# A change to a kernel

A Trainium2 kernel in raw Bass. Each change is traced through the code before it is run; then its result is given, and at the end why.

## The kernel

This version passes the check below. Parts that the changes do not touch are left out, as marked.

~~~python
from contextlib import ExitStack
import numpy as np
import concourse.bass as bass
from concourse import mybir
ALU=mybir.AluOpType; ACT=mybir.ActivationFunctionType; AX=mybir.AxisListType
F32=mybir.dt.float32; I32=mybir.dt.int32; U32=mybir.dt.uint32; BF16=mybir.dt.bfloat16
P=128; D=64; M=16384; NT=M//P; EPS=1e-5
HALVES=[(0,slice(0,D)),(1,slice(D,P))]
GI=16
AI=32
T=256; C=64; NC=T//C; LANES=2; ITERS=64//2//LANES
DECAY=-0.6065306597126334
PE_STEPS="xg h0 proj glin vtok zz ss BKt At gtk bon G1 G2 L p2 x2 p4 x4 p8 x8 EE MKV E2 Z0 Z1 W W1T Sp0 O0 U1 Sp1 O1 U2 Sp2 O2 U3 O3 yT wo".split()
ACT_STEPS="h0s xs V th za sgt tw ta sq e1 e2 e3 lnk rn BKs Ats gts bons p2s p4s p8s EEs MKVs E2s Z0s W1Ts S1 S2 S3 Os osq lnv rstd yTs".split()
DVE_STEPS="oneh sg w cs cm a kq ssm kn A R b0 B t1 kp K rk g1 g2 l o d1 d2 d4 d8 Z1 W U1 U2 U3 mu oc var on gw gb bv ob og h".split()
# ... lines 16 to 19 left out
NE=262144; EC=NE//P
# ... lines 21 to 24 left out
ROW=24
# ... lines 26 to 29 left out
        self.ps=banks; self.pe=pe; self.act=act; self.dve=dve; self.first=first
# ... lines 31 to 33 left out
def network():
    steps=[("x",1<<b,1<<lv if lv<LOC else 0) for lv in range(1,LOC+1) for b in range(lv-1,-1,-1)]
    for j in range(1,XL+1):
        steps+=[("sign",j,0),("move",2*j-1,0)]+[("x",16<<b,0) for b in range(j-1,-1,-1)]
        steps+=[("move",2*j,0)]+[("x",1<<b,0) for b in range(LOC-1,-1,-1)]
    return steps
def prog(nc, x, embT_d, w1T_d, tb1_d, w2T_d, rows_d, proj_d, wv_d, ag_d, lora_d, bg_d, wo_d, cols_d,
         gam_d, wr_d, br_d, w1_d, b1_d, w2_d, b2_d, qkv_d, proj1_d, wg_d, att_d, lw1_d, lb1_d, lw2_d, lb2_d, fin_d, edges, out):
    with ExitStack() as ctx:
        sb=lambda n,s,d=F32: ctx.enter_context(nc.sbuf_tensor(n,s,d))
        pt=lambda n,s,d=F32: ctx.enter_context(nc.psum_tensor(n,s,d))
        sem=lambda n: ctx.enter_context(nc.semaphore(n))
# ... lines 46 to 52 stand in the diff
        def bump(off,end):
            at=[off]
            def take(shape,dt=F32):
                n=int(np.prod(shape)); n=n if dt!=BF16 else (n+1)//2
                v=arena[:,at[0]:at[0]+n]; at[0]+=n
                assert at[0]<=end,(at[0],end)
                if dt!=F32: v=v.bitcast(dt)
                if len(shape)==2: v=v.rearrange("p (a b) -> p a b",b=shape[1])
                if len(shape)==3: v=v.rearrange("p (a b c) -> p a b c",b=shape[1],c=shape[2])
                return v
            take.at=at
            return take
# ... lines 65 to 67 left out
        thr=sb("node_thresholds",[P,NT],I32); frow=sb("row_firsts_all",[P,P]); piv=sb("pivots",[P,RC//64]); prevk=sb("previous_row_last",[P,1])
        r1=sb("search_a",[P,NT]); r2=sb("search_b",[P,NT]); r3=sb("search_c",[P,NT]); idx1=sb("pivot_row_idx",[P,NT],I32); idx2=sb("key_block_idx",[P,NT],I32)
        endp=sb("end_pos",[P,NT]); startp=sb("start_pos",[P,NT]); none_=sb("no_edges",[P,NT]); sidx=sb("start_idx",[P,NT],I32); eidx=sb("end_idx",[P,NT],I32)
        zrow=sb("zero_word",[1,1]); rowk=sb("row_flags",[P,8]); rowi=sb("row_ints",[P,8],I32); fidx=sb("first_end_idx",[P,1],I32); didx=sb("first_dst_idx",[P,1],I32)
        sorting=bump(S0,TOTAL); K=[sorting([RC]),sorting([RC])]
        late=bump(A0,C0); gidx=late([RC],I32); cont=late([RC]); neg=late([RC]); nodeG=late([NT,ROW]); esf=late([NT,4])
        rowx=late([3,20]); crow=late([2,20]); fixr=late([ROW]); fixw=late([2,4]); dst0=late([ROW]); cT=late([5,P]); cM=late([P+1]); cS=late([P+1]); zfill=bump(11400,C0)([512])
        land2=bump(D0,TOTAL)([NT,32]); land3=bump(A0,C0)([NT,64]); same=bump(3*RC,C0)([RC])
        strm=bump(C0,D0); adx=strm([RC,4]); rch=strm([NB*CW,ROW]).rearrange("p (s c) f -> p s c f",s=NB)
        ee=strm([CW,4]); mm_=strm([CW+1,4]); xe=strm([2*CW,4]).rearrange("p (k c) f -> p k c f",k=2); carry=strm([2,ROW])
        s_ld=sem("edges_loaded"); s_const=sem("constants_ready"); s_v=sem("dve_step"); s_key=sem("keys_ready")
        s_sd=sem("sort_block_ready"); s_st=sem("sort_block_stored"); s_sl=sem("sort_block_loaded")
        s_ks=sem("keys_stored"); s_fr=sem("row_firsts_loaded"); s_i2=sem("search_indices_ready"); s_l2=sem("pivots_gathered"); s_l3=sem("blocks_gathered")
        s_eps=sem("end_positions_ready"); s_ep=sem("end_positions_stored"); s_epl=sem("start_positions_loaded"); s_zf=sem("zeros_for_terms_ready"); s_zs=sem("terms_zeroed")
        s_gi=sem("gather_indices_ready"); s_ads=sem("dst_terms_scattered"); s_adl=sem("dst_terms_loaded"); s_d0=sem("first_dst_gathered")
        s_gat=[sem(f"gathered_{k}") for k in range(NB)]; s_sum=sem("sums_ready"); s_sst=[sem(f"sums_stored_{k}") for k in range(NB)]
        s_xa=sem("exp_arguments_ready"); s_xd=sem("exp_done"); s_ct=sem("carry_ready"); s_cp=sem("carry_transposed"); s_ca=sem("carry_exp_arguments"); s_ce=sem("carry_exp_done")
        s_fg=sem("first_ends_gathered"); s_fw2=sem("first_ends_ready"); s_fs=sem("first_ends_scattered"); s_eg=[sem(f"ends_gathered_{g}") for g in range(NT//32)]
        s_na=sem("node_exp_arguments"); s_ne=sem("node_exp_done")
        front=bump(A0,S0)
# ... lines 88 to 93 left out
        tab=front([2,2*D]); tm=front([2,D]); tst=front([4])
        embT=front([256])[0:D]; w1T=front([D])[0:D]; w2T=front([D])[0:D]; tb1=front([1])[0:D]; hT=front([256])[0:D]
# ... lines 96 to 99 left out
        s_tv=sem("table_variance")
        early=bump(front.at[0],S0); dst_i=early([EC],I32); src_i=early([EC],I32)
        L=[]
        for l in range(LANES):
            B=Lane(PS[4*l:4*l+4],sem(f"pe_step_{l}"),sem(f"act_step_{l}"),sem(f"dve_step_{l}"),1); L.append(B)
            B.ld=sem(f"tokens_loaded_{l}"); B.tk=front([512],I32)
            B.oneh=front([2,512]); B.x=front([257]); B.h0=front([4,D]); B.th=front([T]); B.za=front([T])
            B.sg=front([2,T]); B.w=front([T]); B.a=front([T]); B.cs=front([T]); B.e1=front([T])
            B.e2=front([T]); B.e3=front([T]); B.kq=front([T]); B.kp=front([T])
# ... lines 109 to 115 left out
        s_w=sem("weights_loaded"); s_c=sem("masks_ready"); s_cb=sem("masks_copied"); s_prep=sem("weights_ready");
        s_t=sem("table_matmul"); s_ta=sem("table_act"); s_tt=sem("table_ready"); s_out=sem("out_stored"); s_z=sem("zeros_ready"); s_g=sem("pool_chain")
        col=lambda n: cols[:,COLS.index(n):COLS.index(n)+1]
        STEPS=dict(pe=PE_STEPS,act=ACT_STEPS,dve=DVE_STEPS)
        def mk(eng,me):
            def wait(l,i,*names):
                for e,st,sm in (("pe",PE_STEPS,L[l].pe),("act",ACT_STEPS,L[l].act),("dve",DVE_STEPS,L[l].dve)):
                    at=[st.index(nm.split(":")[1]) for nm in names if nm.split(":")[0]==e]
                    if at: eng.wait_ge(sm,i*len(st)+max(at)+(2 if e=="dve" else 1))
                if me=="pe": nc.tensor.ldweights(zero_b[:,:],tile_position=(0,0))
            return wait
        def c4(t): return t.rearrange("p (c t) -> p c t",c=4)
# ... lines 128 to 134 stand in the diff
        iot=sb("iota8",[P,8]); iot_i=sb("iota8_i",[P,8],I32); mk_i=sb("mask_iota",[P,2],I32); mkf=sb("mask_iota_f",[P,2])
        eps=sb("eps",[P,1])
        xn=bump(C0,D0)([NT,D])
        sq=bump(C0+8192,D0)([NT,D])
        lst=sb("ln_stat",[P,4,NT])
        s_la=sem("norm_to_act"); s_lb=sem("norm_from_act"); s_lc=sem("norm_log")
        def lanes(pref,n,banks,first=0):
            return [Lane(PS[l*banks:(l+1)*banks],sem(f"{pref}_pe_{l}"),sem(f"{pref}_act_{l}"),sem(f"{pref}_dve_{l}"),first) for l in range(n)]
        big=bump(A0,C0); xTa=big([NT//2,P])
        take=bump(C0+8192,D0)
        GC=NT//2; lgs=take([GC,8]); t8=take([GC,8]); q0=take([GC,8]); q1=take([GC,8]); lg2=take([GC,8])
        m1=take([GC]); m2=take([GC]); i1=take([GC]); dd0=take([GC]); w12=take([2,GC]); iom=take([8])
        wfa=take([NT+4,8]); gT=take([8,512])
# ... lines 148 to 158 stand in the diff
            B.PT=take([4,P]); B.mx=take([8]); B.rs=take([8]); B.o=take([D]); B.oT=take([P])
        GL=lanes("gat",2,4,first=1); take=bump(C0+8192,D0)
        for B in GL:
            B.xs=take([4,D]); B.xT=take([512]); B.tm=take([4,16])
        YL=lanes("ffn1",2,4,first=1); take=bump(D0,D0+5130)
        for B in YL:
            B.xT=take([512]); B.hT=take([2,512]); B.ys=take([2,512])
        s_xst=[sem("xT_stored_0"),sem("xT_stored_1")]; s_tst=[sem("table_stored_0"),sem("table_stored_1")]
        s_xld=[sem("xT_loaded_0"),sem("xT_loaded_1")]; s_yst=[[sem(f"y{q}_stored_{l}") for l in range(2)] for q in range(2)]
        s_fw=sem("layer0_weights_loaded"); s_w2=sem("layer1_weights_loaded"); s_one=sem("ones_rows_ready")
        def need(eng,B,steps,i,*names,gate=False):
            for e,sm in (("pe",B.pe),("act",B.act),("dve",B.dve)):
# ... lines 171 to 178 left out
        GT=32; NG=NT//GT
        fa_=bump(C0,C0+8192)
# ... lines 181 to 186 left out
        ends=bump(C0+8192+NB*CW*ROW+2048,D0)([NT,ROW])
        fy=bump(S0,TOTAL); yb=[fy([8,4*D]),fy([8,4*D])]
        s_th=sem("gate_difference_ready"); s_tw=sem("gate_tanh_ready"); s_yl=[sem("y_loaded_0"),sem("y_loaded_1")]; s_yu=sem("y_used"); s_fn=sem("tokens_ready"); s_fv=sem("final_variance"); s_fl=sem("final_log"); s_fr2=sem("final_rstd")
        s_fin=sem("final_rows_loaded"); s_ya=sem("y_added")
# ... lines 191 to 193 left out
        sums3=sums_d.rearrange("(p c) f -> p c f",p=P)
        x4=xTd.rearrange("(n p) t -> p n t",p=D); y4=yd.rearrange("(n p) (q f) -> p n q f",p=P,q=2)
        @block.sync
        def _(sp):
# ... lines 198 to 201 left out
            for q,(d,s) in enumerate([(embT[:,:],embT_d),(w1T[:,:],w1T_d),(w2T[:,:],w2T_d),(tb1[:,:],tb1_d),(rows[:,:,:],rows_d),
# ... lines 203 to 210 left out
                    sp.wait_ge(s_st,16*n)
                    sp.dma_start(K[1-k].rearrange("p (q l) -> p q l",l=16),sortx).then_inc(s_sl,16)
            sp.wait_ge(s_sd,2*XL+1)
            sp.dma_start(keys2,K[0]).then_inc(s_ks,16)
            sp.dma_start(piv_d,piv[:,:]).then_inc(s_ks,16)
            with nc.allow_non_contiguous_dma(reason="one word per row"):
                sp.dma_start(first_d.unsqueeze(1),piv[:,0:1]).then_inc(s_ks,16)
            sp.dma_start(ep_d[0:1].unsqueeze(0),zrow[:,:]).then_inc(s_ep,16)
            sp.wait_ge(s_ks,48)
            sp.dma_start(frow[:,:],first_d.unsqueeze(0).broadcast_to((P,P))).then_inc(s_fr,16)
            with nc.allow_non_contiguous_dma(reason="one word per row"):
                sp.dma_start(prevk[1:P,:],keys2[0:P-1,RC-1:RC]).then_inc(s_fr,16)
# ... lines 223 to 231 stand in the diff
            with nc.allow_non_contiguous_dma(reason="node order"):
                sp.dma_start(ep_d[1:M+1].rearrange("(t q) -> q t",q=P),endp[:,:]).then_inc(s_ep,16)
                sp.wait_ge(s_ep,32)
                sp.dma_start(startp[:,:],ep_d[0:M].rearrange("(t q) -> q t",q=P)).then_inc(s_epl,16)
            x4=xTd.rearrange("(n p) t -> p n t",p=D)
            t4=tbl.rearrange("(n p) f -> p n f",p=P)
            sp.wait_ge(s_zf,1)
            sp.dma_start(ad_e.rearrange("(p a b) f -> p a (b f)",p=P,a=16),zfill.unsqueeze(1).broadcast_to((P,16,512))).then_inc(s_zs,16)
            with sp.Fori(0,GI) as i:
                for l in range(2):
                    need(sp,GL[l],G_STEPS,i,"act:xTs")
                    sp.dma_start(x4[:,bass.ds(i*2+l,1),:],GL[l].xT[0:D].unsqueeze(1)).then_inc(s_xst[l],16)
# ... lines 244 to 247 left out
            def y_load(i):
                for l in range(2):
                    if i: need(sp,YL[l],Y_STEPS,i-1,"pe:h3")
                    sp.dma_start(YL[l].xT[0:D].unsqueeze(1),x4[:,i*2+l:i*2+l+1,:]).then_inc(s_xld[l],16)
# ... lines 252 to 257 left out
            sp.wait_ge(s_ads,16*NT)
            sp.dma_start(adx,ad_e.rearrange("(p c) f -> p c f",p=P)).then_inc(s_adl,16)
# ... lines 260 to 273 left out
            with sp.Fori(1,NT//16) as i:
                y_in(i,False)
            sp.wait_ge(s_fn,1)
            sp.dma_start(out.rearrange("(n p) f -> p n f",p=P), H[:,:,:]).then_inc(s_out,16)
            sp.wait_ge(s_out,16)
        @block.gpsimd
        def _(pool):
            G=nc.gpsimd; n=[0]
            def lk(ins):
                n[0]+=1; ins.then_inc(s_g,1); pool.wait_ge(s_g,n[0])
            lk(G.iota(rowp_i[:,:], pattern=[[0,1]], base=0, channel_multiplier=1))
            lk(G.iota(sgn_i[:,:], pattern=[[0,8]], base=0, channel_multiplier=1))
            lk(G.iota(thr[:,:], pattern=[[P,NT]], base=1, channel_multiplier=1))
            lk(G.memset(zrow[:,:],0.0)); lk(G.memset(prevk[:,:],0.0))
            G.memset(zero_b[:,:],0.0).then_inc(s_const,1)
            pool.wait_ge(s_const,1)
            lk(G.iota(iot_i[:,:],pattern=[[1,8]],base=0,channel_multiplier=0))
            lk(G.iota(mk_i[:,:],pattern=[[0,2]],base=0,channel_multiplier=1))
            G.memset(ones_f[:,:],1.0).then_inc(s_mc,1)
            pool.wait_ge(s_mc,1)
            lk(G.memset(raw[:,:,:],0.0))
            lk(G.memset(graw[:,:,:],0.0)); lk(G.memset(wo[:,:,:],0.0)); G.memset(lora[:,:,:],0.0).then_inc(s_z,1)
            pool.wait_ge(s_z,1)
            lk(G.iota(ip_i[:,:],pattern=[[P,2]],base=0,channel_multiplier=1))
            lk(G.memset(onesblk[:,:],0.0));
            lk(G.memset(flag[:,:],1.0))
            lk(G.memset(onesblk[0:D,0:D],1.0)); lk(G.memset(onesblk[D:P,D:P],1.0))
            lk(G.memset(flag.rearrange("p (c t) -> p c t",c=NC)[:,:,0:1],0.0))
            aff=lambda o,pat,mult,base,op: G.affine_select(out=o,in_=ones_f[0:o.shape[0],0:64] if len(o.shape)==2 and o.shape[1]==64 else ones_f[:,:],compare_op=op,fill=0.0,base=base,pattern=pat,channel_multiplier=mult)
# ... lines 303 to 306 left out
            lk(G.iota(jb_i[:,:],pattern=[[1,4],[0,16]],base=0,channel_multiplier=0))
            G.iota(pb_i[:,:],pattern=[[0,1]],base=0,channel_multiplier=1).then_inc(s_c,1)
# ... lines 309 to 311 left out
            G.memset(zfill,0.0).then_inc(s_zf,1)
            pool.wait_ge(s_i2,1)
            for t in range(NT):
                G.indirect_dma_start(out=land2[:,t,:],out_offset=None,in_=piv_d,in_offset=bass.IndirectOffsetOnAxis(ap=idx1[:,t:t+1],axis=0)).then_inc(s_l2,16)
            pool.wait_ge(s_i2,2)
            for t in range(NT):
                G.indirect_dma_start(out=land3[:,t,:],out_offset=None,in_=keysb,in_offset=bass.IndirectOffsetOnAxis(ap=idx2[:,t:t+1],axis=0)).then_inc(s_l3,16)
            pool.wait_ge(s_gi,1); pool.wait_ge(s_zs,16)
            for i in range(GI):
                for l in range(2):
                    need(pool,GL[l],G_STEPS,i,"dve:rd")
                    for t in range((i*2+l)*4,(i*2+l)*4+4):
                        G.indirect_dma_start(out=ad_e,out_offset=bass.IndirectOffsetOnAxis(ap=sidx[:,t:t+1],axis=0),
                            in_=nodeG[:,t,20:24],in_offset=None,bounds_check=NE-1,oob_is_err=False).then_inc(s_ads,16)
            ended(pool,GL,G_STEPS,GI)
            for l in range(2): pool.wait_ge(s_tst[l],16*GI)
            G.indirect_dma_start(out=dst0,out_offset=None,in_=tbl,in_offset=bass.IndirectOffsetOnAxis(ap=didx[:,0:1],axis=0)).then_inc(s_d0,16)
            for j in range(NCH):
                if j>=NB: pool.wait_ge(s_sst[j%NB],16*(j//NB))
                for c in range(CW):
                    G.indirect_dma_start(out=rch[:,j%NB,c,:],out_offset=None,in_=tbl,
                        in_offset=bass.IndirectOffsetOnAxis(ap=gidx[:,j*CW+c:j*CW+c+1],axis=0)).then_inc(s_gat[j%NB],16)
            for k in range(NB): pool.wait_ge(s_sst[k],16*len(range(k,NCH,NB)))
            G.indirect_dma_start(out=fixr,out_offset=None,in_=sums_d,in_offset=bass.IndirectOffsetOnAxis(ap=fidx[:,0:1],axis=0)).then_inc(s_fg,16)
            pool.wait_ge(s_fw2,1)
            G.indirect_dma_start(out=sums_d,out_offset=bass.IndirectOffsetOnAxis(ap=fidx[:,0:1],axis=0),in_=fixr,in_offset=None).then_inc(s_fs,16)
            pool.wait_ge(s_fs,16)
            for t in range(NT):
                G.indirect_dma_start(out=ends[:,t,:],out_offset=None,in_=sums_d,in_offset=bass.IndirectOffsetOnAxis(ap=eidx[:,t:t+1],axis=0)).then_inc(s_eg[t//GT],16)
        @block.tensor
        def _(pe):
            mm=lambda o,a,b,st=True,sp_=True: nc.tensor.matmul(o,a,b,start=st,stop=sp_,skip_group_check=True)
            ps0=L[0].ps
            pe.wait_ge(s_w,16*16)
            mm(ps0[0][0:D,0:256],w1T[:,:],embT[:,:]).then_inc(s_t,1)
            pe.wait_ge(s_ta,1)
            for v in range(2):
                r=mm(ps0[1][:,v*D:(v+1)*D],hT[:,v*P:(v+1)*P],w2T[:,:])
# ... lines 350 to 353 left out
            def it(i):
# ... lines 355 to 359 left out
                def xg(l,B,w):
                    w("dve:oneh")
                    for h,s in halves:
                        for v in range(2):
                            r=mm(B.ps[0][s,0:T],tab[:,v,0:D],B.oneh[:,v,h*T:(h+1)*T],v==0,v==1)
                    return r
                step(xg)
                def h0(l,B,w):
                    for t in range(4):
                        for v in range(2):
                            r=mm(B.ps[1][:,t*D:(t+1)*D],B.oneh[:,v,t*P:(t+1)*P],tab[:,v,D:2*D],v==0,v==1)
                    return r
                step(h0)
                def proj(l,B,w):
                    w("act:xs")
                    for q in range(4):
                        o=B.ps[q//2][:,(q%2)*T:(q%2+1)*T]
                        mm(o,wx[:,q,:],B.x[:,1:257],True,False); r=mm(o,ws[:,q,:],B.x[:,0:256],False,True)
                    return r
                step(proj)
                def glin(l,B,w):
                    for h,s in halves:
                        o=B.ps[2][:,h*T:(h+1)*T]
                        mm(o,gx[:,h,:],B.x[:,1:257],True,False); r=mm(o,gsf[:,h,:],B.x[:,0:256],False,True)
                    return r
                step(glin)
                def vtok(l,B,w):
                    for c in range(4):
                        for h,s in halves:
                            o=B.ps[3][s,c*D:(c+1)*D]
                            mm(o,B.x[s,1+c*D:1+c*D+D],vx[s,:],True,False); r=mm(o,B.x[s,c*D:c*D+D],vs[s,:],False,True)
                    return r
                step(vtok)
                def zz(l,B,w):
                    w("act:th","act:za")
                    mm(B.ps[1][:,0:T],lora[:,0,:],B.th[:,:]); return mm(B.ps[1][:,T:2*T],lora[:,1,:],B.za[:,:])
                step(zz)
                def ss(l,B,w):
                    w("act:sq","act:sgt")
                    return mm(B.ps[2][:,0:T],onesblk[:,:],B.sq[:,:])
                step(ss)
                def each(o,a,b,l,B):
                    for c in range(4):
                        for h,s in halves:
                            r=mm(o(c)[s],a(c)[s],b(c)[s])
# ... lines 405 to 414 left out
                def gtk(l,B,w):
                    w("dve:sg","dve:ssm")
                    for c in range(4):
                        for h,s in halves:
                            r=mm(B.ps[2][s,T+c*D:T+(c+1)*D],B.sg[:,h,c*D:(c+1)*D],bg[:,:])
                    return r
                step(gtk)
                def bon(l,B,w):
                    w("dve:rk","act:Ats")
                    for c in range(4):
                        for h,s in halves:
                            r=mm(B.ps[3][s,T+c:T+c+1],B.rk[s,c*D:(c+1)*D],col("r_k")[s])
# ... lines 427 to 496 left out
                for c in range(4):
                    if c:
                        def U(l,B,w):
                            w("act:W1Ts",f"act:S{c}")
                            for h,s in halves: r=mm(B.ps[2][s,c*D:(c+1)*D],B.W1T[s,c,:],B.S[s,c,:])
                            return r
                        step(U)
                    if c<3:
                        def Sp(l,B,w):
                            if c: w(f"dve:U{c}")
                            for h,s in halves:
                                o=B.ps[1][s,c*D:(c+1)*D]
                                mm(o,B.BK[s,0,c,:],uu(B,c)[s],True,False)
                                r=mm(o,B.BK[s,1,c,:],B.V[s,c,:],False,c==0)
                                if c: r=mm(o,idh[s],B.S[s,c,:],False,True)
                            return r
                        step(Sp)
                    def Oc(l,B,w):
                        if c==3: w("dve:U3")
                        for h,s in halves:
                            o=B.ps[3][s,c*D:(c+1)*D]
                            mm(o,B.g1[s,c,1,:],uu(B,c)[s],True,False)
                            r=mm(o,B.g2[s,c,1,:],B.V[s,c,:],False,c==0)
                            if c: r=mm(o,B.AR[s,c,1,:],B.S[s,c,:],False,True)
# ... lines 521 to 526 left out
                def wof(l,B,w):
                    w("act:yTs")
                    for t in range(2):
                        r=mm(B.ps[0][:,T+t*P:T+(t+1)*P],B.yT[:,t*P:(t+1)*P],wo[:,:,:].rearrange("p h d -> p (h d)"))
# ... lines 531 to 536 left out
            pe.wait_ge(s_mc,1); pe.wait_ge(s_fw,16*10)
            def turned(g):
# ... lines 539 to 541 left out
                r.then_inc(s_xt,1)
            def logits(g):
                pe.wait_ge(s_xs,g+1)
                for u in range(4):
                    for l,s in HALVES: r=mm(PS[(2,6)[g//8]+l][:,(4*(g%8)+u)*8:(4*(g%8)+u+1)*8],xTa[s,4*g+u,:],fwr[s,:])
                r.then_inc(s_lg,1)
            turned(0)
            for g in range(1,NK+1):
                if g<NK: turned(g)
                logits(g-1)
            for b in range(8):
                pe.wait_ge(s_gw,b//4+1)
                if b>=4: pe.wait_ge(s_ws,b-3)
                for k in range(4):
                    for u in range(4):
                        t=8*(2*b+k//2)+2*u+k%2
                        r=mm(PS[(4,5,0,1)[b%4]][32*k:32*k+32,u*P:(u+1)*P],wfa[:,t:t+4,:].rearrange("p a b -> p (a b)"),ident[:,:])
                r.then_inc(s_wt,1)
            pe.wait_ge(s_ws,8); pe.wait_ge(s_xs,NK)
            LAST=8*NK
            def hidden(l,n):
# ... lines 563 to 588 stand in the diff
                    for B in AL:
                        need(pe,B,A_STEPS,i,*names)
                        fn(B).then_inc(B.pe,1)
                def xT(B):
                    pe.wait_ge(B.dve,i*len(A_STEPS["dve"])+1)
                    return mm(B.ps[0][0:D,0:P],B.xs,ident[:,:])
                step(xT,"act:xs")
                def qkv(B):
                    for h,s in HALVES:
                        w=slice(h*D,(h+1)*D)
                        mm(B.ps[0][s,P:P+D],aw[0:D+1,0:D],B.xT[0:D+1,w])
                        mm(B.ps[0][s,P+D:2*P],aw[0:D+1,D:2*D],B.xT[0:D+1,w])
                        for _,s2 in HALVES: r=mm(B.ps[0][s2,2*P+h*D:2*P+(h+1)*D],B.xT[0:D+1,w],aw[0:D+1,2*D:3*D])
                    return r
                step(qkv,"act:xTs")
                step(lambda B: mm(B.ps[1][:,:],B.Q,B.K.rearrange("p h j -> p (h j)")),"act:q","dve:kb")
                def PT(B):
                    for g in range(4): r=mm(B.ps[1][:,g*P:(g+1)*P],B.E[:,2*g:2*g+2,:].rearrange("p a b -> p (a b)"),ident[:,:])
                    return r
                step(PT,"act:ex","dve:sb")
                def pv(B):
                    for h,s in HALVES:
                        for g in range(4):
                            r=mm(B.ps[0][s,384+g*16:384+(g+1)*16],B.PT[:,g,h*D:(h+1)*D],B.V[:,h,g*16:(g+1)*16])
                    return r
                step(pv,"act:PTs","dve:vb")
                step(lambda B: mm(B.ps[0][0:D,0:P],B.o,ident[:,:]),"dve:on")
                step(lambda B: mm(B.ps[0][:,448:512],B.oT[0:D+1],ap[0:D+1]),"act:oTs")
            ended(pe,AL,A_STEPS,AI)
            with pe.Fori(0,GI) as i:
# ... lines 619 to 622 left out
                def xT(B):
                    for t in range(4): r=mm(B.ps[0][0:D,t*P:(t+1)*P],B.xs[:,t,:],ident[:,:])
                    return r
                step(xT,"act:xs")
                def hg(B):
                    for t in range(4): r=mm(B.ps[1][:,t*16:(t+1)*16],B.xT[0:D,t*P:(t+1)*P],gw[0:D])
# ... lines 629 to 631 left out
            with pe.Fori(0,GI) as i:
                def h(e,B): return mm(B.ps[e%2][:,:],lw1[0:D,e,:],B.xT[0:D])
                def y(e,B):
                    for t in range(4): r=mm(four(B.ps[2+e//2][:,:])[:,t,(e%2)*D:(e%2+1)*D],B.hT[:,e%2,t*P:(t+1)*P],lw2[:,e,:])
                    return r
                for k,e in [("h",0),("h",1),("y",0),("h",2),("y",1),("h",3),("y",2),("y",3)]:
                    for l,B in enumerate(YL):
# ... lines 639 to 652 left out
        def _(act):
            A=nc.scalar
            act.wait_ge(s_t,1)
            A.activation(hT[:,:],L[0].ps[0][0:D,0:256],ACT.Relu,bias=tb1[:,0:1]).then_inc(s_ta,1)
# ... lines 657 to 664 left out
            for l in range(LANES): act.dma_start(L[l].tk[:,:],xr[l:l+1,:].broadcast_to((P,512))).then_inc(L[l].ld,16)
            def it(i):
# ... lines 667 to 671 left out
                for l in range(LANES):
                    wait(l,i,"dve:oneh")
                    act.dma_start(L[l].tk[:,:],xr[bass.ds((i+1)*LANES+l,1),:].broadcast_to((P,512))).then_inc(L[l].ld,16)
# ... lines 675 to 679 left out
                step(lambda B:A.activation(B.w[:,:],B.ps[1][:,0:T],ACT.Tanh,scale=0.5,bias=col("b_w2")),"pe:zz")
                step(lambda B:A.activation(B.a[:,:],B.ps[1][:,T:2*T],ACT.Tanh,scale=0.5,bias=col("b_a2")),"pe:zz")
                step(lambda B:A.activation(B.sq[:,:],B.ps[0][:,T:2*T],ACT.Square,scale=col("k_k")),"pe:proj")
                step(lambda B:A.activation(B.e1[:,:],B.cs[:,:],ACT.Exp),"dve:cs")
                step(lambda B:A.activation(B.e2[:,:],B.cm[:,:],ACT.Exp),"dve:cm")
                step(lambda B:A.activation(B.e3[:,:],B.cs[:,:],ACT.Exp,scale=-1.0),"dve:cs")
                step(lambda B:A.activation(B.rn[:,:],B.b0[:,:],ACT.Ln,scale=float(2**30)),"dve:ssm")
                step(lambda B:A.activation(B.rn[:,:],B.rn[:,:],ACT.Exp,scale=-0.5,bias=lnb[:,0:1]),"act:lnk")
# ... lines 688 to 703 left out
                step(lambda B:A.activation(B.st[:,:,2],B.st[:,:,1],ACT.Ln,scale=1.0/D,bias=lnb[:,1:2]),"dve:var")
# ... lines 705 to 711 left out
            def norm_act(k):
                for c in range(2):
# ... lines 714 to 717 left out
                    A.activation(lst[:,2,h],lst[:,1,h],ACT.Ln,scale=1.0/D,bias=eps[:,0:1]).then_inc(s_lc,1)
                    act.wait_ge(s_lc,nl[0]//2)
                    A.activation(lst[:,3,h],lst[:,2,h],ACT.Exp,scale=-0.5).then_inc(s_lb,1)
            norm_act(0); norm_act(1)
            act.wait_ge(s_fw,16*10)
            for g in range(NK):
                act.wait_ge(s_xt,g+1)
                A.activation(xTa[:,4*g:4*g+4,:].rearrange("p u t -> p (u t)"),PS[g%2][:,:],ACT.Identity,scale=fgam[:,0:1],bias=fgam[:,1:2]).then_inc(s_xs,1)
            for c in range(2):
                act.wait_ge(s_gd,c+1)
                A.activation(dd0,dd0,ACT.Tanh,scale=0.5).then_inc(s_gt,1)
                for b in range(4*c,4*c+4):
                    act.wait_ge(s_wt,b+1)
                    A.copy(gT[:,b,:],PS[(4,5,0,1)[b%4]][:,:]).then_inc(s_ws,1)
# ... lines 732 to 740 stand in the diff
                def step(fn,*names):
                    for l,B in enumerate(AL):
                        need(act,B,A_STEPS,i,*names)
                        fn(B,l).then_inc(B.act,1)
                def xs(B,l):
                    return A.copy(B.xs.unsqueeze(1),xn[:,bass.ds(i*4+l,1),:])
                step(xs)
                step(lambda B,l:A.copy(B.xT[0:D],B.ps[0][0:D,0:P]),"pe:xT")
                def q(B,l):
                    A.copy(B.Q[0:D,0:D],B.ps[0][0:D,P:P+D]); return A.copy(B.Q[D:P,D:P],B.ps[0][D:P,P:P+D])
                step(q,"pe:qkv")
                step(lambda B,l:A.activation(B.E,B.E,ACT.Exp,scale=8**-0.5),"dve:sb")
# ... lines 753 to 756 left out
            def gat(i,first):
                def step(fn,*names):
                    for l,B in enumerate(GL):
# ... lines 760 to 773 left out
            for j in range(NCH):
                for i in range(FPC*j,min(FPC*j+FPC,GI)):
                    for u in range(4):
                        for B in YL:
                            need(act,B,Y_STEPS,i,f"pe:h{u}")
                            A.activation(B.hT[:,u%2,:],B.ps[u%2][:,:],ACT.Gelu,bias=lb1[:,u:u+1]).then_inc(B.act,1)
# ... lines 780 to 785 left out
            for g in range(NG):
# ... lines 787 to 790 left out
                A.activation(F.st[:,2,:],F.st[:,1,:],ACT.Ln,scale=1.0/16,bias=eps[:,0:1]).then_inc(s_fl,1)
# ... lines 792 to 796 left out
        def _(dve):
# ... lines 798 to 830 left out
            for q,m in enumerate(["mr","mk","mw","ma"]):
# ... lines 832 to 840 left out
            bc=lambda r: rows[:,r,:].unsqueeze(1).broadcast_to((P,2,D))
            h0=tab[:,:,D:2*D]; xl=tab[:,:,0:D]
            lk(V.tensor_tensor(h0,L[0].ps[1][:,0:2*D].rearrange("p (v d) -> p v d",v=2),bc(0),ALU.add))
            def norm(dst,k):
                lk(V.tensor_reduce(tst[:,2:4],h0,AX.X,ALU.add))
                lk(V.tensor_scalar(tst[:,2:4],tst[:,2:4],1.0/D,None,ALU.mult))
                lk(V.tensor_tensor(dst,h0,tst[:,2:4].unsqueeze(2).broadcast_to((P,2,D)),ALU.subtract))
                lk(V.tensor_tensor(tm[:,:,:],dst,dst,ALU.mult))
                lk(V.tensor_reduce(tst[:,2:4],tm[:,:,:],AX.X,ALU.add))
                V.tensor_scalar(tst[:,2:4],tst[:,2:4],1.0/D,EPS,ALU.mult,ALU.add).then_inc(s_tv,1)
                dve.wait_ge(s_ta,3+2*k)
                lk(V.tensor_tensor(dst,dst,tst[:,0:2].unsqueeze(2).broadcast_to((P,2,D)),ALU.mult))
# ... lines 853 to 860 left out
            r4=lambda t,k: t.unsqueeze(1).broadcast_to((P,4)+tuple(t.shape[1:]))
            s4=lambda t: t.unsqueeze(2).broadcast_to((P,4,D))
            NET=network(); at=[0]; hold=[0.0]; src=[0]; PASS=8
            thf=thr[:,:].bitcast(F32)
            def exchange(d,up):
                x,y=K[src[0]],K[1-src[0]]
# ... lines 867 to 876 left out
            def below(t0,n,w,keys,c,out):
                lk(V.tensor_tensor(c,keys,thf[:,t0:t0+n].unsqueeze(2).broadcast_to((P,n,w)),ALU.is_lt))
                lk(V.tensor_reduce(out[:,t0:t0+n],c,AX.X,ALU.add))
            def sort_step():
                k=at[0]; at[0]+=1
                if k<len(NET):
                    kind,d,up=NET[k]
                    if kind=="x":
                        if NET[k-1][0]=="move": dve.wait_ge(s_sl,16*NET[k-1][1])
                        exchange(d,up); src[0]=1-src[0]
                    elif kind=="sign":
                        lk(V.tensor_scalar(K[1-src[0]],K[src[0]],sgm[:,d:d+1],None,ALU.mult)); src[0]=1-src[0]
                    else:
                        assert src[0]==merge_at((d+1)//2,(d+1)%2)
                        V.tensor_copy(rowbase[:,:],rowp_f[:,:]).then_inc(s_sd,1)
                        src[0]=1-src[0]
                elif k==len(NET):
                    assert src[0]==0
                    lk(V.tensor_copy(piv[:,:],K[0].rearrange("p (j k) -> p j k",k=64)[:,:,0]))
                    V.tensor_copy(rowbase[:,:],rowp_f[:,:]).then_inc(s_sd,1)
                elif k<=len(NET)+PASS:
                    t=(k-len(NET)-1)*NT//PASS; n=NT//PASS
                    dve.wait_ge(s_fr,32)
                    below(t,n,P,frow[:,:].unsqueeze(1).broadcast_to((P,n,P)),K[1].rearrange("p (t w) -> p t w",w=P),r1)
# ... lines 901 to 913 left out
            def it(i):
# ... lines 915 to 931 left out
                step(lambda B,l:V.scalar_tensor_tensor(out=B.AR[:,:,0,:],in0=c4(B.kq),scalar=-1.0,in1=c4(B.e2),op0=ALU.mult,op1=ALU.mult),"dve:kn","act:e2")
# ... lines 933 to 955 left out
                step(oc,"dve:mu")
# ... lines 957 to 965 left out
                step(lambda B,l:V.tensor_tensor(H[:,bass.ds((i*LANES+l)*4,4),:].rearrange("p (h t) d -> p h t d",t=2),B.ps[0][:,T:2*T].rearrange("p (t h d) -> p h t d",t=2,h=2),B.h0[:,:,:].rearrange("p (h t) d -> p h t d",t=2),ALU.add),"pe:wo","act:h0s")
# ... lines 967 to 975 left out
            def norm(src,dst,each=None):
                for c in range(2):
                    h=slice(c*D,(c+1)*D); row=lambda k: lst[:,k,h].unsqueeze(2).broadcast_to((P,D,D))
                    lk(V.tensor_reduce(lst[:,0,h],src[:,h,:],AX.X,ALU.add))
                    V.scalar_tensor_tensor(out=dst[:,h,:],in0=row(0),scalar=-1.0/D,in1=src[:,h,:],op0=ALU.mult,op1=ALU.add).then_inc(s_la,1)
# ... lines 981 to 983 left out
                    last=V.tensor_tensor(dst[:,h,:],dst[:,h,:],row(3),ALU.mult)
                    if each is None: lk(last)
                    else: last.then_inc(each,1); dve.wait_ge(each,c+1)
            norm(H[:,:,:],xn)
            b4=lambda t: t.unsqueeze(1).broadcast_to((P,4)+tuple(t.shape[1:]))
            norm(xn,xn,s_xn)
            V.tensor_scalar(iom,iot[:,:],-8.0,None,ALU.add)
            V.memset(wfa[:,NT:NT+4,:],0.0)
            V.tensor_copy(i2[0:D],ident[0:D,0:D]); V.tensor_copy(i2[D:P],ident[D:P,D:P])
            dve.wait_ge(s_fw,16*10)
            g8=lambda t: t.unsqueeze(2).broadcast_to((P,GC,8)); r8=lambda t: t.unsqueeze(1).broadcast_to((P,GC,8))
            for c in range(2):
                dve.wait_ge(s_lg,8*c+8)
                for l in range(2): last=V.tensor_tensor(lgs.rearrange("p (v l) e -> p v l e",l=2)[:,:,l,:],PS[(2,6)[c]+l][:,0:256].rearrange("p (t e) -> p t e",e=8),fbr.unsqueeze(1).broadcast_to((P,GC//2,8)),ALU.add)
                lk(last)
                for lv,m,q in ((lgs,m1,q0),(lg2,m2,q1)):
                    lk(V.tensor_reduce(m,lv,AX.X,ALU.max))
                    lk(V.tensor_tensor(t8,lv,g8(m),ALU.is_equal))
                    lk(V.tensor_tensor(t8,t8,r8(iom),ALU.mult))
                    lk(V.tensor_reduce(i1,t8,AX.X,ALU.min))
                    lk(V.tensor_tensor(q,r8(iom),g8(i1),ALU.is_equal))
                    if q is q0: lk(V.scalar_tensor_tensor(out=lg2,in0=q,scalar=-BIG,in1=lgs,op0=ALU.mult,op1=ALU.add))
                V.tensor_tensor(dd0,m1,m2,ALU.subtract).then_inc(s_gd,1)
                dve.wait_ge(s_gt,c+1)
                V.tensor_scalar(w12[:,0,:],dd0,0.5,0.5,ALU.mult,ALU.add)
                lk(V.tensor_scalar(w12[:,1,:],dd0,-0.5,0.5,ALU.mult,ALU.add))
                V.tensor_tensor(q0,q0,g8(w12[:,0,:]),ALU.mult)
# ... lines 1011 to 1041 stand in the diff
            lk(V.tensor_scalar(mk_i[:,0:1],mk_i[:,0:1],6,None,ALU.logical_shift_right))
            lk(V.tensor_copy(mkf[:,:],mk_i[:,:]))
            V.tensor_scalar(hmask,iot[:,:],mkf[:,1:2],None,ALU.is_equal)
            V.tensor_scalar(vmask,iot[:,0:2],mkf[:,0:1],None,ALU.is_equal)
            for B in AL:
                V.memset(B.xT[D:D+1],1.0); V.memset(B.oT[D:D+1],1.0)
                V.memset(B.Q[0:D,D:P],0.0); V.memset(B.Q[D:P,0:D],0.0).then_inc(B.dve,1)
            for B in AL: dve.wait_ge(B.dve,1)
            dve.wait_ge(s_w2,16*8)
            h8=lambda t: t.unsqueeze(2).broadcast_to((P,8,D))
            sc=lambda B: B.ps[1][:,:].rearrange("p (h j) -> p h j",h=8)
            def prepare(i):
                ki=K[0].bitcast(I32); kd=K[1].bitcast(I32)
                if i==13:
                    dve.wait_ge(s_l2,16*NT)
                    below(0,NT,32,land2,land2,r2)
# ... lines 1058 to 1061 left out
                if i==24:
                    dve.wait_ge(s_l3,16*NT)
                    below(0,NT,64,land3,land3,r3)
# ... lines 1065 to 1097 left out
            for i in range(AI):
                prepare(i)
                def step(fn,*names):
                    for l,B in enumerate(AL):
                        need(dve,B,A_STEPS,i,*names)
                        fn(B,l).then_inc(B.dve,1)
                step(lambda B,l:V.tensor_tensor(B.K,B.ps[0][:,P+D:2*P].unsqueeze(1).broadcast_to((P,8,D)),h8(hmask),ALU.mult),"act:q")
                def vb(B,l):
                    v=lambda t: t.rearrange("p (g e d) -> p g e d",g=8,e=2)
                    return V.tensor_tensor(v(B.V.rearrange("p w f -> p (w f)")),v(B.ps[0][:,2*P:3*P]),vmask.unsqueeze(1).unsqueeze(3).broadcast_to((P,8,2,8)),ALU.mult)
# ... lines 1108 to 1112 left out
                step(lambda B,l:V.tensor_tensor(B.o.rearrange("p (h d) -> p h d",h=8),B.ps[0][:,384:448].rearrange("p (h d) -> p h d",h=8),B.rs.unsqueeze(2).broadcast_to((P,8,8)),ALU.mult),"pe:pv","dve:rc")
                def hh(B,l):
                    v=H[:,bass.ds(i*4+l,1),:]
                    return V.tensor_tensor(v,v,B.ps[0][:,448:512].unsqueeze(1),ALU.add)
                step(hh,"pe:pj")
            ended(dve,AL,A_STEPS,AI)
            norm(H[:,:,:],xn)
            for B in GL: V.memset(B.tm,0.0).then_inc(B.dve,1)
            with dve.Fori(0,GI) as i:
                def step(fn,*names):
                    for l,B in enumerate(GL):
# ... lines 1124 to 1126 left out
                for k,(m,r_) in enumerate((("hgs","ms"),("hgs","md"))):
                    step(lambda B,l:V.tensor_tensor(B.tm,nodeG[:,bass.ds((i*2+l)*4,4),0:16],b4(gatt[:,k,:]),ALU.mult),"act:hgs",*(["dve:rs"] if k else []))
                    step(lambda B,l:V.tensor_reduce(nodeG[:,bass.ds((i*2+l)*4,4),16+4*k:20+4*k],B.tm.rearrange("p t (g e) -> p t g e",g=4),AX.X,ALU.add),f"dve:{r_}")
# ... lines 1130 to 1135 left out
            def bias1(i):
                for q in range(2):
                    for l,B in enumerate(YL):
# ... lines 1139 to 1143 left out
            for j in range(NCH):
# ... lines 1145 to 1160 left out
                lk(V.tensor_tensor(xe[:,0],mm_[:,0:CW,:],neg[:,cs].unsqueeze(2).broadcast_to((P,CW,4)),ALU.add))
# ... lines 1162 to 1166 left out
                lk(V.tensor_tensor(h4,h4,xe[:,1].unsqueeze(3).broadcast_to((P,CW,4,4)),ALU.mult))
# ... lines 1168 to 1174 left out
            V.tensor_copy(rowx[:,1,0:16].rearrange("p (g e) -> p g e",e=4),cr[:,20:24].unsqueeze(2).broadcast_to((P,4,4)))
            V.tensor_copy(rowx[:,1,16:20],cr[:,20:24])
            V.tensor_copy(rowx[:,2,:],rowk[:,6:7].broadcast_to((P,20))).then_inc(s_ct,1)
# ... lines 1178 to 1196 left out
            f4=lambda t: t.rearrange("p (g e) -> p g e",e=4); w4=lambda k: fixw[:,k,:].unsqueeze(2).broadcast_to((P,4,4))
# ... lines 1198 to 1203 left out
            for g in range(NG):
                F=FS[g%2]; ts=slice(g*GT,(g+1)*GT)
                E=ends[:,ts,:]; G4=nodeG[:,ts,:]
                g4=lambda t: t.rearrange("p n (g e) -> p n g e",g=4); x4_=lambda t: t.unsqueeze(3).broadcast_to((P,GT,4,4))
                r16=lambda k: fin[:,k,:].unsqueeze(1).broadcast_to((P,GT,16)); c16=lambda k: F.st[:,k,:].unsqueeze(2).broadcast_to((P,GT,16))
                e4=lambda t: t.unsqueeze(2).broadcast_to((P,GT,4))
# ... lines 1210 to 1244 left out
                for k in range(2): last=V.tensor_tensor(F.q4[:,k],iot[:,0:4].unsqueeze(1).broadcast_to((P,GT,4)),e4(F.mf2[:,:,k]),ALU.is_equal)
# ... lines 1246 to 1250 left out
                for u in range(GT//8):
                    k=g*(GT//8)+u; b=k%2
                    dve.wait_ge(s_yl[b],16*(k//2)+16)
                    V.tensor_tensor(ey(yt),ey(yb[b]),F.wf4[:,u*8:u*8+8,:].unsqueeze(3).broadcast_to((P,8,4,D)),ALU.mult).then_inc(s_yu,1)
# ... lines 1255 to 1257 left out
                    v=H[:,k*8:k*8+8,:]
# ... lines 1259 to 1261 left out
def kernel(**q):
# ... lines 1263 to 1269 left out
    rep=lambda v: _np.broadcast_to(v,(128,)+v.shape)
# ... lines 1271 to 1292 left out
~~~

## The check

Each version is built for the chip and then run in the instruction-level simulator with its race detector on. The run must end, and the outputs must be finite and agree with the reference within bounds. A version can fail by a data race, a semaphore race, a deadlock, NaN or inf, wrong values, a read of memory that it has not written, or a refusal by the build. The simulator fills memory that was never written with NaN and refuses most reads of bytes that still belong to an earlier tile.

## Change 1, to the kernel above

~~~diff
--- before.py
+++ after.py
@@ -46,7 +46,7 @@
         dram=lambda n,s,d=F32: nc.dram_tensor(n,s,d,kind="Internal").ap()
         xTd=dram("xT_d",(32*D,512)); tbl=dram("node_table",(M,ROW)); yd=dram("expert_out",(M,4*D))
         keys_d=dram("sorted_keys",(NE,)); sort_d=dram("sort_exchange",(NE,)); piv_d=dram("row_pivots",(P,RC//64)); first_d=dram("row_firsts",(P,))
-        ep_d=dram("end_positions",(M+1,)); ad_e=dram("edge_dst_terms",(NE,4)); sums_d=dram("sums_sorted",(NE,ROW))
+        ep_d=dram("end_positions",(M+1,)); gd=dram("expert_gates",(4,8,8,512)); ad_e=dram("edge_dst_terms",(NE,4)); sums_d=dram("sums_sorted",(NE,ROW))
         H=sb("h_res",[P,NT,D]); ident=sb("ident",[P,P]); ones_f=sb("ones_f",[P,P])
         A0=0; C0=12164; D0=31620; TOTAL=42300; S0=TOTAL-2*RC
         arena=sb("arena",[P,TOTAL])
@@ -128,7 +128,7 @@
         halves=HALVES
         s_mc=sem("layer_masks_ready")
         con=bump(D0+4400,S0)
-        fgam=con([2]); fwr=con([8]); fbr=con([8]); fw1=con([8,P]); fb1=con([8]); fw2=con([8,D]); fb2=con([D]); i2=con([D])
+        fgam=con([2]); fwr=con([8]); fbr=con([8]); fw1=con([8,P]); fb1=con([8]); fw2=con([8,D]); fb2=[con([4]),con([4])]; i2=con([D])
         con2=bump(D0+5130,S0)
         aw=con2([3*D]); ap=con2([D]); hmask=con2([8]); vmask=con2([2])
         gw=con2([16]); gatt=con2([2,16]); lw1=con2([4,P]); lb1=con2([4]); lw2=con2([4,D]); lb2=con2([4,D])
@@ -148,11 +148,13 @@
         FL=[]
         for l in range(2):
             B=Lane(PS[4*l:4*l+4],None,None,None,0); FL.append(B)
-            B.hT=big([2,512]); B.tm=take([2,512]); B.acc=take([512])
-            B.h,B.y=(sem(f"ffn0_{n}_{l}") for n in ("hidden","expert_out"))
-            B.ge,B.mu,B.ad=(sem(f"ffn0_{n}_{l}") for n in ("gelu","gated","added"))
+            B.hT=big([2,512]); B.acc=take([2,512]); B.tm=(take,big)[l]([2,512])
+            B.G=bump(C0+4096*l,C0+4096*l+4096)([2,4,512])
+            B.h,B.y,B.bk=(sem(f"ffn0_{n}_{l}") for n in ("hidden","expert_out","turned_back"))
+            B.ge,B.mu,B.ad,B.ha=(sem(f"ffn0_{n}_{l}") for n in ("gelu","gated","added","result_added"))
+            B.gl=[sem(f"ffn0_gates_loaded_{l}{b}") for b in range(2)]
         s_xn=sem("ffn0_norm_half"); s_xt=sem("ffn0_turned"); s_xs=sem("ffn0_turned_copied"); s_lg=sem("ffn0_logits"); s_gd=sem("ffn0_gate_difference"); s_gt=sem("ffn0_gate_tanh")
-        s_gw=sem("ffn0_gates"); s_wt=sem("ffn0_gates_turned"); s_ws=sem("ffn0_gates_copied"); NK=NT//8
+        s_gw=sem("ffn0_gates"); s_wt=sem("ffn0_gates_turned"); s_ws=sem("ffn0_gates_copied"); s_gst=[sem(f"ffn0_gates_stored_{c}") for c in range(2)]; NK=NT//8
         AL=lanes("attn1",4,2,first=1); take=bump(C0+8192,D0)
         for B in AL:
             B.xs=take([D]); B.xT=take([P]); B.Q=take([P]); B.K=take([8,D]); B.V=take([2,D]); B.E=take([8,D])
@@ -223,9 +225,22 @@
             for l in range(LANES):
                 sp.wait_ge(L[l].ld,16*(ITERS+1))
                 sp.wait_ge(L[l].dve,ITERS*len(DVE_STEPS)+1); sp.wait_ge(L[l].pe,ITERS*len(PE_STEPS)); sp.wait_ge(L[l].act,ITERS*len(ACT_STEPS))
-            for dst,src in [(fgam,gam_d),(fwr,wr_d),(fbr,br_d),(fw1,w1_d),(fb1,b1_d),(fw2,w2_d)]+[(fb2[32*k:32*k+8],b2_d) for k in range(4)]:
+            for dst,src in [(fgam,gam_d),(fwr,wr_d),(fbr,br_d),(fw1,w1_d),(fb1,b1_d),(fw2,w2_d)]:
                 sp.dma_start(dst,src).then_inc(s_fw,16)
-            for B in FL: sp.wait_ge(B.ad,5*NK); sp.wait_ge(B.y,9*NK)
+            with nc.allow_non_contiguous_dma(reason="one bias per partition"):
+                for l in range(2):
+                    for h,s in HALVES: sp.dma_start(fb2[l][s],b2_d.rearrange("(q a) d -> a d q",a=2)[h^l]).then_inc(s_fw,16)
+            for c in range(2):
+                sp.wait_ge(s_ws,4*c+4)
+                for j in range(4): sp.dma_start(gd[j,:,4*c:4*c+4,:],gT[32*j:32*j+8,4*c:4*c+4,:]).then_inc(s_gst[c],16)
+            sp.wait_ge(s_xt,NK)
+            for k in range(NK):
+                for l,B in enumerate(FL):
+                    if l==0 and k%8==0: sp.wait_ge(s_gst[k//8],64)
+                    if k>=2: sp.wait_ge(B.mu,4*(k-1))
+                    for h,s in HALVES:
+                        sp.dma_start(B.G[s,k%2,:,:],gd[(k%2)*2+l].rearrange("(q a) b t -> a q b t",a=2)[h^l,:,k//2,:].unsqueeze(0).broadcast_to((D,4,512))).then_inc(B.gl[k%2],16)
+            for B in FL: sp.wait_ge(B.ha,NK); sp.wait_ge(B.y,8*NK); sp.wait_ge(B.bk,NK); sp.wait_ge(B.gl[0],16*NK); sp.wait_ge(B.gl[1],16*NK)
             for dst,src in [(aw[0:D+1],qkv_d),(ap[0:D+1],proj1_d),(gw[0:D],wg_d),(gatt,att_d),(lw1[0:D],lw1_d),(lb1,lb1_d),(lw2,lw2_d),(lb2,lb2_d)]:
                 sp.dma_start(dst,src).then_inc(s_w2,16)
             sp.wait_ge(s_eps,1)
@@ -563,26 +578,29 @@
                 B=FL[l]; s=HALVES[l][1]
                 if n>=2: pe.wait_ge(B.ge,n-1)
                 mm(B.ps[n%2][:,:],fw1[s,n%8,:],xTa[s,4*(n//8):4*(n//8)+4,:].rearrange("p u t -> p (u t)")).then_inc(B.h,1)
-            def biased(l,k):
-                B=FL[l]; s=32*((k%2)*2+l); m=5*k
-                if m>=2: pe.wait_ge(B.mu,m-1)
-                for u in range(4): r=mm(B.ps[2+m%2][:,u*D:(u+1)*D],gT[s:s+8,k//2,u*P:(u+1)*P],fb2[s:s+8,:])
-                r.then_inc(B.y,1)
             def expert(l,n):
-                B=FL[l]; e=n%8; m=5*(n//8)+1+e//2; o=(e%2)*256
-                if e%2==0 and m>=2: pe.wait_ge(B.mu,m-1)
+                B=FL[l]; e=n%8; k=n//8; q=e//2; m=5*k+(0,1,3,4)[q]
+                if e%2==0:
+                    if q<2 and k: pe.wait_ge(B.mu,4*k-1+q)
+                    if q==2: pe.wait_ge(B.mu,4*k+2)
+                    if q==3: pe.wait_ge(B.ha,k) if k else pe.wait_ge(B.mu,1)
                 pe.wait_ge(B.ge,n+1)
-                for u in range(4): r=mm(B.ps[2+m%2][:,o+u*D:o+(u+1)*D],B.hT[:,n%2,u*P:(u+1)*P],fw2[:,e,:])
-                r.then_inc(B.y,1)
+                mm(B.ps[2+m%2][HALVES[(e%2)^l][1],:],fw2[:,e,:],B.hT[:,n%2,:]).then_inc(B.y,1)
+            def back(l,k):
+                B=FL[l]; m=5*(k+1)+2
+                pe.wait_ge(B.ad,3*k+3); pe.wait_ge(B.mu,4*k+5 if k+1<NK else 4*NK)
+                for u in range(4): r=mm(B.ps[2+m%2][:,u*D:(u+1)*D],B.acc[:,k%2,u*P:(u+1)*P],i2)
+                r.then_inc(B.bk,1)
             for n in range(2):
                 for l in range(2): hidden(l,n)
             for n in range(LAST):
-                if n%8==0:
-                    for l in range(2): biased(l,n//8)
+                if n%8==4 and n>8:
+                    for l in range(2): back(l,n//8-1)
                 for l in range(2): expert(l,n)
                 for l in range(2):
                     if n+2<LAST: hidden(l,n+2)
-            for B in FL: pe.wait_ge(B.mu,5*NK); pe.wait_ge(B.ge,LAST)
+            for l in range(2): back(l,NK-1)
+            for B in FL: pe.wait_ge(B.ha,NK); pe.wait_ge(B.ge,LAST)
             pe.wait_ge(s_w2,16*8)
             with pe.Fori(0,AI) as i:
                 def step(fn,*names):
@@ -732,9 +750,9 @@
             for n in range(8*NK):
                 for B in FL:
                     act.wait_ge(B.h,n+1)
-                    if n>=2: act.wait_ge(B.y,9*((n-2)//8)+(n-2)%8+2)
+                    if n>=2: act.wait_ge(B.y,n-1)
                     A.activation(B.hT[:,n%2,:],B.ps[n%2][:,:],ACT.Gelu,bias=fb1[:,n%8:n%8+1]).then_inc(B.ge,1)
-            for B in FL: act.wait_ge(B.ad,5*NK)
+            for B in FL: act.wait_ge(B.ha,NK)
             norm_act(2)
             s_=slice
             with act.Fori(0,AI) as i:
@@ -1011,31 +1029,30 @@
                 lk(V.tensor_tensor(q1,q1,g8(w12[:,1,:]),ALU.mult))
                 V.tensor_tensor(wfa[:,c*GC:(c+1)*GC,:],q0,q1,ALU.add).then_inc(s_gw,1)
                 dve.wait_ge(s_gw,c+1)
-            e2=lambda t: t.rearrange("p (e u d) -> p e u d",e=2,u=4)
+            def result(l,k):
+                B=FL[l]; m=5*(k+1)+2; v=H[:,8*k:8*k+8,:].rearrange("p (u a) d -> p u a d",a=2)[:,:,l,:]
+                dve.wait_ge(B.bk,k+1)
+                V.tensor_tensor(v,v,B.ps[2+m%2][:,0:256].rearrange("p (u d) -> p u d",u=4),ALU.add).then_inc(B.ha,1)
             for k in range(NK):
-                hv=[H[:,8*k:8*k+8,:].rearrange("p (u a) d -> p u a d",a=2)[:,:,l,:] for l in range(2)]
-                for l,B in enumerate(FL):
-                    dve.wait_ge(B.y,9*k+1)
-                    V.tensor_tensor(hv[l],hv[l],B.ps[2+(5*k)%2][:,0:256].rearrange("p (u d) -> p u d",u=4),ALU.add).then_inc(B.mu,1)
                 for q in range(4):
-                    m=5*k+1+q
+                    m=5*k+(0,1,3,4)[q]
+                    if q==2 and k:
+                        for l in range(2): result(l,k-1)
                     for l,B in enumerate(FL):
-                        w=wfa[:,8*k:8*k+8,2*q:2*q+2].rearrange("p (u a) e -> p a e u",a=2)[:,l].unsqueeze(3).broadcast_to((P,2,4,D))
-                        dve.wait_ge(B.y,9*k+2*q+3)
-                        if q==0 and k: dve.wait_ge(B.ad,5*k)
-                        V.tensor_tensor(e2(B.tm[:,q%2,:] if q else B.acc),e2(B.ps[2+m%2][:,:]),w,ALU.mult).then_inc(B.mu,1)
+                        dve.wait_ge(B.y,8*k+2*q+2)
+                        if q==0:
+                            dve.wait_ge(B.gl[k%2],32*(k//2)+32)
+                            if k>=2: dve.wait_ge(B.bk,k-1)
+                        if q==1 and k: dve.wait_ge(B.ad,3*k)
+                        if q==3: dve.wait_ge(B.ad,3*k+1)
+                        V.scalar_tensor_tensor(out=B.tm[:,q%2,:] if q else B.acc[:,k%2,:],in0=B.ps[2+m%2][:,:],scalar=fb2[l][:,q:q+1],in1=B.G[:,k%2,q,:],op0=ALU.add,op1=ALU.mult).then_inc(B.mu,1)
                     if q:
                         for l,B in enumerate(FL):
-                            dve.wait_ge(B.mu,m+1)
-                            if q>1: dve.wait_ge(B.ad,5*k+q-1)
-                            V.tensor_tensor(B.acc,B.acc,B.tm[:,q%2,:],ALU.add).then_inc(B.ad,1)
-                for l,B in enumerate(FL):
-                    dve.wait_ge(B.ad,5*k+3)
-                    V.tensor_tensor(B.acc[:,0:256],B.acc[:,0:256],B.acc[:,256:512],ALU.add).then_inc(B.ad,1)
-                for l,B in enumerate(FL):
-                    dve.wait_ge(B.ad,5*k+4)
-                    V.tensor_tensor(hv[l],hv[l],B.acc[:,0:256].rearrange("p (u d) -> p u d",u=4),ALU.add).then_inc(B.ad,1)
-            for B in FL: dve.wait_ge(B.ad,5*NK); dve.wait_ge(B.y,9*NK); dve.wait_ge(B.ge,8*NK)
+                            dve.wait_ge(B.mu,4*k+q+1)
+                            if q>1: dve.wait_ge(B.ad,3*k+q-1)
+                            V.tensor_tensor(B.acc[:,k%2,:],B.acc[:,k%2,:],B.tm[:,q%2,:],ALU.add).then_inc(B.ad,1)
+            for l in range(2): result(l,NK-1)
+            for B in FL: dve.wait_ge(B.ha,NK); dve.wait_ge(B.y,8*NK); dve.wait_ge(B.ge,8*NK)
             norm(H[:,:,:],xn)
             V.memset(eps[:,:],EPS)
             lk(V.tensor_scalar(mk_i[:,1:2],mk_i[:,0:1],63,3,ALU.bitwise_and,ALU.logical_shift_right))
~~~

### Trace

1. The diff by hunk.
 - A new DRAM tensor `gd` (4,8,8,512).
 - `fb2` becomes two [P,4] tiles.
 - FL buffers: `acc` gets two slots, lane 1's `tm` moves to `big`, and `G` is placed at C0+4096*l. New semaphores are `bk`, `ha`, `gl` and `s_gst`.
 - sync: transposed bias loads, `gT` to `gd` stores, broadcast loads into `G`, new end waits.
 - tensor: `biased` is removed, `expert` writes half a bank transposed, `back` is added.
 - scalar: `B.y` count becomes n-1, end wait on `ha`.
 - vector: the loop uses `scalar_tensor_tensor`, and `result` adds into `H`.

2. Space. `take` has 31620-12164-8192 = 11264 words. With GC=64: 5*512+256+128+8 = 2952, `wfa` 1056, `gT` 4096, giving 8104. Lane 0 adds 1024+1024 and lane 1 adds 1024, giving 11176, or 44704 bytes against 45056. It fits with 352 bytes to spare. `big` holds 8192+2048+1024 = 11264 words of 12164, and `zfill` starts at 11400, above lane 1's `tm`. `con` shrinks. About ten new semaphores on roughly 140 printed ones stay under the 256 on the core that the Trainium skill gives, of which some are reserved.

3. Does `G` overwrite live data? `G` fills C0..C0+8192, exactly `xn`. The transposes read `xn` and count `s_xt` to NK=16; `sp.wait_ge(s_xt,NK)` stands before the first load. The norm's DVE and ACT accesses precede those transposes. The lines of `turned` are partly left out, but `s_xt` is incremented after its last matmul. Later, `norm(H[:,:,:],xn)` rewrites the bytes after DVE has waited for every `gl` count and for `ha` = NK. Closed.

4. Bias loads. `s_fw` gets 6+4 = 10 DMAs, and consumers wait 16*10. `b2_d` (8,64) rearranged to a,d,q gives [64,4], matching `fb2[l][s]`. Half h of lane l holds bias 2q+(h^l). `expert` writes half (e%2)^l, so half h holds parity h^l. The two agree.

5. Gate layout. The turning loop puts tile t=8*(2b+k//2)+2u+k%2 in strip 32k, so strip j is block 2b+j//2, lane j%2. The load takes `gd[(k%2)*2+l]`, column block k//2: for k=5, l=1 that is j=3, b=2, i.e. block 2*2+1 = 5. `[h^l]` picks parity and leaves q. Shapes are [8,4,512] for the stores and (64,4,512) for the loads.

6. DRAM order. Stores for c wait `s_ws` 4 or 8, when ACT has copied those four blocks. Each `s_gst[c]` gets 4*16 = 64; `sp` waits 64 at k=0 and k=8 in lane 0, ahead of lane 1. Blocks 0..7 use b 0..3, which is c=0. DVE and PE reach the `s_ws` producers without needing `G`, so sync is not locked.

7. `gl` counts and slots. Could k and k+2 mix on one semaphore? Each k posts 32. The load for k waits `mu` 4*(k-1), meaning block k-2 is fully multiplied, and that multiply itself waited 32*((k-2)//2)+32. So at most one block per parity is in flight. k=0 waits 32, k=2 waits 64, k=15 waits 32*7+32 = 256, equal to 16*NK at the end. The same `mu` wait frees the slot. No ambiguity remains.

8. PSUM banks. m = 5k+(0,1,3,4)[q], and the returned block k-1 uses 5k+2; banks alternate by m%2.
 - q0 at k: previous user 5k-2 is q2 of k-1, `mu` 4k-1, as waited.
 - q1: 5k-1 is q3 of k-1, `mu` 4k, as waited.
 - q2: 5k+1, `mu` 4k+2.
 - q3: 5k+2 is the back result, `ha` k; at k=0 bank 0 was last m=0, `mu` 1.
 - `back` for k: 5(k+1), `mu` 4k+5. For k=15, m=82 and `mu` 64 covers everything.
 The odd expert follows its even one on the same queue, in different quadrants, so its `first_mm` clear does not touch the other half. The Trainium skill's PSUM page puts the zero region at bank × written quadrants, and each matmul is start and stop at once. DVE never reads a bank that PE is writing.

9. `y`, `ge`, `h`. `y` is n+1 after expert n. ACT overwrites `hT[n%2]` after expert n-2, count n-1. DVE waits 8k+2q+2: k=0 q=0 is 2, k=7 q=2 is 62, k=15 q=3 is 128.

10. DVE chains. `tm[1]` at q1 was read by q3's add of k-1, `ad` 3k, and `tm[0]` at q2 is covered by that wait too. `tm[1]` at q3 waits 3k+1. The q1 add waits `mu` 4k+2, covering both operands; q2 and q3 adds wait `ad` 3k+1 and 3k+2. `acc[k%2]` at q0 waits `bk` k-1, the read by `back` of k-2. `back` of k waits `ad` 3k+3, the complete sum. Each holds.

11. Deadlock question. At n=12 PE runs `back(l,0)`, needing `ad` 3 and `mu` 5. DVE gives `mu` 5 at k=1 q0 after `y` 10, already posted at n=9. `result(0)` sits before q2 of block 1 and needs `bk` 1, which that `back` posts, with `y` 12 waited ahead of it, posted by n=11. PE's q3 at n=14 needs `ha` 1, which `result` gives without q2. At the end, `back(l,15)` needs `mu` 64 and `ad` 48, both before the last `result`. At k≥2, `bk` k-1 was issued in block k-1. No cycle.

12. Values and operands. `scalar_tensor_tensor` has one PSUM input, one SBUF input and a [P,1] fp32 scalar: (y+b)*gate. `back` multiplies by `i2`, identity stacked twice, so out[t,d] = acc[d,t]+acc[64+d,t], all eight experts. `i2` is written by DVE long before the `ad` that PE waits on. The output [128,64] per u matches `H`'s tile 8k+2u+l.

13. Exit. Second-layer weights overlay `fw1`, `fw2`, `fb2` and `i2`; `sp` waits `ha`, `y`, `bk` and `gl`, which end all their readers. ACT's `norm_act(2)` writes over `gT` and `acc` after `ha` NK in both lanes, behind the store reads through `s_gst` to `gl` to DVE. DVE writes `hmask` into old `fw1` after `y` 8*NK. `s_xt` and `s_ws` totals are unchanged.

14. Weighing. No place followed leaves an unordered access, a bad count or a cycle. The riskiest new access is the broadcast DMA into `G` over `xn`, closed by `sp.wait_ge(s_xt,NK)` and by `mu` 4*(k-1) for reuse. Residual doubt lies in unseen lines that might use a removed name. The forecast is a pass.

Verdict before the run: it passes the check (chance of passing: 88 in 100).

### Result

The version passed the check. It also gave the right result on a Trainium2 chip.

## Why change 1 passed

A near version failed with a semaphore race:

~~~text
SemaphoreRace: DVE (I-16831) waits for semaphore $173 ffn0_gates_loaded_0 >= 32, which can be met by SP (I-166) (incremented it to 16), SP (I-167) (incremented it to 32) and also by SP (I-170) (incremented it to 48), SP (I-171) (incremented it to 64): on hardware the wait may pass after either.
~~~

From that version to this one:

~~~diff
--- before.py
+++ after.py
@@ -152,5 +152,6 @@
             B.G=bump(C0+4096*l,C0+4096*l+4096)([2,4,512])
             B.h,B.y,B.bk=(sem(f"ffn0_{n}_{l}") for n in ("hidden","expert_out","turned_back"))
-            B.ge,B.mu,B.ad,B.ha,B.gl=(sem(f"ffn0_{n}_{l}") for n in ("gelu","gated","added","result_added","gates_loaded"))
+            B.ge,B.mu,B.ad,B.ha=(sem(f"ffn0_{n}_{l}") for n in ("gelu","gated","added","result_added"))
+            B.gl=[sem(f"ffn0_gates_loaded_{l}{b}") for b in range(2)]
         s_xn=sem("ffn0_norm_half"); s_xt=sem("ffn0_turned"); s_xs=sem("ffn0_turned_copied"); s_lg=sem("ffn0_logits"); s_gd=sem("ffn0_gate_difference"); s_gt=sem("ffn0_gate_tanh")
         s_gw=sem("ffn0_gates"); s_wt=sem("ffn0_gates_turned"); s_ws=sem("ffn0_gates_copied"); s_gst=[sem(f"ffn0_gates_stored_{c}") for c in range(2)]; NK=NT//8
@@ -239,6 +240,6 @@
                     if k>=2: sp.wait_ge(B.mu,4*(k-1))
                     for h,s in HALVES:
-                        sp.dma_start(B.G[s,k%2,:,:],gd[(k%2)*2+l].rearrange("(q a) b t -> a q b t",a=2)[h^l,:,k//2,:].unsqueeze(0).broadcast_to((D,4,512))).then_inc(B.gl,16)
-            for B in FL: sp.wait_ge(B.ha,NK); sp.wait_ge(B.y,8*NK); sp.wait_ge(B.bk,NK); sp.wait_ge(B.gl,32*NK)
+                        sp.dma_start(B.G[s,k%2,:,:],gd[(k%2)*2+l].rearrange("(q a) b t -> a q b t",a=2)[h^l,:,k//2,:].unsqueeze(0).broadcast_to((D,4,512))).then_inc(B.gl[k%2],16)
+            for B in FL: sp.wait_ge(B.ha,NK); sp.wait_ge(B.y,8*NK); sp.wait_ge(B.bk,NK); sp.wait_ge(B.gl[0],16*NK); sp.wait_ge(B.gl[1],16*NK)
             for dst,src in [(aw[0:D+1],qkv_d),(ap[0:D+1],proj1_d),(gw[0:D],wg_d),(gatt,att_d),(lw1[0:D],lw1_d),(lb1,lb1_d),(lw2,lw2_d),(lb2,lb2_d)]:
                 sp.dma_start(dst,src).then_inc(s_w2,16)
@@ -1041,5 +1042,5 @@
                         dve.wait_ge(B.y,8*k+2*q+2)
                         if q==0:
-                            dve.wait_ge(B.gl,32*k+32)
+                            dve.wait_ge(B.gl[k%2],32*(k//2)+32)
                             if k>=2: dve.wait_ge(B.bk,k-1)
                         if q==1 and k: dve.wait_ge(B.ad,3*k)
~~~

The weakest point is the completion count for the double-buffered `G`. The loads for k=0 and k=1 are both issued with no `mu` wait between them, since `if k>=2` starts the throttling.

The near version put both on one `B.gl`. DVE's `ffn0_gates_loaded_0 >= 32` was meant for k=0, whose two DMAs are I-166 and I-167. The two of k=1, I-170 and I-171, raise the same semaphore. The DMA page gives the rule: transfers finish independently and their completions are not ordered by queue, so increments of k=1 can fill the count before k=0 has landed. It asks for one semaphore per in-flight slot. Message and page agree.

Here `then_inc(B.gl[k%2],16)` splits by slot, and DVE waits `32*(k//2)+32`. The next load on the same semaphore waits `mu` 4*(k-1). Block k-2's fourth multiply posts that value, and its first multiply had already waited for all 32 increments of that load. So each waited value counts one slot's complete pair of half loads, and the same `mu` wait protects the slot from being overwritten. The final sync wait takes 16*NK = 256 on each semaphore: eight loads of 32.

The trace in hindsight. Step 7 decided it: it asked whether k and k+2 could mix on one semaphore and closed that with `mu` 4*(k-1). The bank, `y`, `ad`, `bk` and `ha` counts of steps 8 to 11 recount correctly, as does step 2's 11176 words with 352 bytes spare. Step 14 names `G` over `xn` as the riskiest access; the near run shows that the per-slot split of `gl`, traced in step 7, was at least as delicate. Step 13 on `norm_act(2)` writing over `gT` and `acc` rests on left-out lines, and step 3 partly on those of `turned`. The simulator pass settles those doubts for the checker, and the chip run gave the right result.

To carry over. When a change prefetches DMA loads into alternating slots, check that slots whose loads can be in flight together have separate completion semaphores, and that the next load on each is ordered after the wait for the slot's full previous count or after the increments which that wait counts.
